# A change to a kernel

A Trainium2 kernel in Tile. Each change is traced through the code before it is run; then its result is given, and at the end why.

## The inputs

From the reference program:

~~~python
kernel_name = 'mk_gps_d4_gnn_r8_c858e6'
~~~

The reference program's inputs, by name, type and shape:

~~~text
x: float32 [1250, 512]
src: int32 [21250]
dst: int32 [21250]
edge_attr_2: float32 [21250, 2]
edge_weight: float32 [21250]
L0_gnn_Wl: float32 [3, 512, 512]
L0_gnn_bl: float32 [3, 512]
L0_gnn_Wr: float32 [3, 512, 512]
L0_gnn_br: float32 [3, 512]
L0_gnn_We: float32 [3, 2, 512]
L0_gnn_att: float32 [3, 512]
L0_gnn_b_out: float32 [3, 512]
L0_gnn_gamma: float32 [3, 512]
L0_gnn_beta: float32 [3, 512]
L0_mix_W_qkv: float32 [512, 1536]
L0_mix_W_out: float32 [512, 512]
L0_mix_b_out: float32 [512]
L0_ffn_gate_w: float32 [1, 512, 8]
L0_ffn_experts: float32 [8, 512, 512]
L1_gnn_W1: float32 [512, 1024]
L1_gnn_att_src1: float32 [4, 256]
L1_gnn_att_dst1: float32 [4, 256]
L1_gnn_b1: float32 [1024]
L1_gnn_W2: float32 [1024, 1024]
L1_gnn_att_src2: float32 [4, 256]
L1_gnn_att_dst2: float32 [4, 256]
L1_gnn_b2: float32 [1024]
L1_gnn_fcW: float32 [1024, 512]
L1_gnn_fcb: float32 [512]
L1_mix_Wq: float32 [512, 512]
L1_mix_Wk: float32 [512, 512]
L1_mix_Wv: float32 [512, 512]
L1_mix_W1: float32 [512, 512]
L1_mix_W2: float32 [512, 512]
L1_ffn_gate_w: float32 [8, 512]
L1_ffn_gate_b: float32 [8]
L1_ffn_sw1: float32 [2, 256, 512]
L1_ffn_sb1: float32 [2, 256]
L1_ffn_sw2: float32 [2, 512, 256]
L1_ffn_sb2: float32 [2, 512]
L1_ffn_rw1: float32 [8, 256, 512]
L1_ffn_rb1: float32 [8, 256]
L1_ffn_rw2: float32 [8, 512, 256]
L1_ffn_rb2: float32 [8, 512]
L2_gnn_W_bases: float32 [512, 256]
L2_gnn_W_comb: float32 [512, 32]
L2_gnn_b_comb: float32 [32]
L2_gnn_conv_bias: float32 [512]
L2_gnn_W_res: float32 [512, 512]
L2_gnn_b_res: float32 [512]
L2_gnn_gamma: float32 [512]
L2_gnn_beta: float32 [512]
L2_mix_W_qkv: float32 [1536, 512]
L2_mix_W_out: float32 [512, 512]
L2_mix_b_out: float32 [512]
L2_ffn_rc_w1: float32 [512, 512, 3]
L2_ffn_rc_b1: float32 [512]
L2_ffn_rc_w2: float32 [10, 512, 3]
L2_ffn_rc_b2: float32 [10]
L2_ffn_sh_w1: float32 [256, 512, 9]
L2_ffn_sh_b1: float32 [256]
L2_ffn_sh_w2: float32 [512, 256, 1]
L2_ffn_sh_b2: float32 [512]
L2_ffn_e_w1: float32 [10, 512, 256]
L2_ffn_e_b1: float32 [10, 256]
L2_ffn_e_w2: float32 [10, 256, 512]
L2_ffn_e_b2: float32 [10, 512]
L2_ffn_ln_g: float32 [512]
L2_ffn_ln_b: float32 [512]
L3_gnn_W: float32 [512, 512]
L3_gnn_b: float32 [512]
L3_mix_w_qkv: float32 [1536, 512]
L3_mix_w_out: float32 [512, 512]
L3_mix_b_out: float32 [512]
L3_ffn_Wg: float32 [512, 32]
L3_ffn_W1: float32 [32, 512, 512]
L3_ffn_b1: float32 [32, 512]
L3_ffn_W2: float32 [32, 512, 512]
L3_ffn_b2: float32 [32, 512]
~~~

## The kernel

This version passes the check below. Parts that the changes do not touch are left out, as marked.

~~~python
from contextlib import ExitStack
import numpy as np
import concourse.bacc as bacc
import concourse.bass as bass
import concourse.tile as tile
from concourse import mybir
from concourse.bass_utils import run_bass_kernel_spmd
F32 = mybir.dt.float32
F32R = mybir.dt.float32r
BF16 = mybir.dt.bfloat16
F16 = mybir.dt.float16
I32 = mybir.dt.int32
U32 = mybir.dt.uint32
U16 = mybir.dt.uint16
AF = mybir.ActivationFunctionType
ALU = mybir.AluOpType
AX = mybir.AxisListType
N = 1250
D = 512
NT = 10
NP = NT * 128
LAST = N - (NT - 1) * 128
E = 21250
# ... lines 24 to 29 stand in the diff
GE = 4
NG = 54
T = NG * GE
BIG = 2.0 ** 100
SLICES = ((0, 512), (512, 512), (1024, 256))
CSL = ((0, 417), (417, 417), (834, 416))
CAP = 98
def rows(t):
    return LAST if t == NT - 1 else 128
class Net:
    def __init__(self, ctx, tc, I):
        self.tc, self.nc, self.I = tc, tc.nc, I
        nc = self.nc
        self.const = ctx.enter_context(tc.tile_pool(name="const", bufs=1))
        self.dram = ctx.enter_context(
            tc.tile_pool(name="dram", bufs=1, space=bass.MemoryType.DRAM))
        self.wp = ctx.enter_context(tc.tile_pool(name="weights", bufs=4))
        self.bp = ctx.enter_context(tc.tile_pool(name="biases", bufs=5))
        self.ps = ctx.enter_context(
            tc.tile_pool(name="psum", bufs=4, space=bass.MemoryType.PSUM))
        self.sm = ctx.enter_context(tc.tile_pool(name="small", bufs=2))
# ... lines 51 to 53 left out
        self.ones = c.tile([128, 128], F32, name="ones")
        nc.vector.memset(self.ones, 1.0)
        ji = c.tile([128, 128], F32, name="iota_free")
        nc.gpsimd.iota(ji, pattern=[[1, 128]], base=0, channel_multiplier=0,
                       allow_small_or_imprecise_dtypes=True)
        self.iota = ji
        pi = c.tile([128, 1], F32, name="iota_part")
        nc.gpsimd.iota(pi, pattern=[[0, 1]], base=0, channel_multiplier=1,
                       allow_small_or_imprecise_dtypes=True)
        self.part = pi
        self.ident = c.tile([128, 128], F32, name="ident")
        nc.vector.tensor_scalar(self.ident, ji, pi, None, op0=ALU.is_equal)
        self.identb = c.tile([128, 128], BF16, name="identb")
        nc.vector.tensor_copy(self.identb, self.ident)
        self.tri = c.tile([128, 128], F32, name="tri")
        nc.vector.tensor_scalar(self.tri, ji, pi, None, op0=ALU.is_gt)
        self.pair = c.tile([128, 128], F32, name="pair")
# ... lines 71 to 76 stand in the diff
            nc.gpsimd.memset(self.heads8[0:64, f, 2 * f:2 * f + 1], 1.0)
            nc.gpsimd.memset(self.heads8[64:128, f, 2 * f + 1:2 * f + 2], 1.0)
        self.rows8 = c.tile([8, 4, 128], F32, name="rows8")
        q = self.tp([8, 4, 128])
        for f in range(4):
            nc.tensor.transpose(q[:, f, :], self.heads8[:, f, :], self.ident)
        nc.vector.tensor_copy(self.rows8, q)
        self.dummy = c.tile([128, NT], F32, name="dummy")
        nc.vector.memset(self.dummy, 0.0)
        nc.vector.tensor_scalar(self.dummy[:, NT - 1:NT], pi, float(LAST), None, op0=ALU.is_ge)
    def mm(self, shape=(128, 512), dt=F32):
        return self.ps.tile(list(shape), dt, tag="mm", name="mm")
    def tp(self, shape, dt=F32):
        return self.ps.tile(list(shape), dt, tag="tp", name="tp")
    def evac(self, out, psum):
        self._evac ^= 1
        if self._evac:
            self.nc.scalar.copy(out, psum)
        else:
            self.nc.vector.tensor_copy(out, psum)
    def weight(self, src, k, n):
        w = self.wp.tile([128, k, n], F32, tag="w", name="w")
        self.nc.sync.dma_start(w, src.rearrange("(k p) n -> p k n", p=128))
        return w
    def rowvec(self, src, n=D):
        b = self.bp.tile([128, n], F32, tag="b", name="b")
        self.nc.sync.dma_start(b, src.unsqueeze(0).to_broadcast([128, n]))
        return b
    def colvec(self, src, k):
        b = self.sm.tile([128, k], F32, tag="cv%d" % k, name="cv")
        self.nc.sync.dma_start(b, src.rearrange("(k p) -> p k", p=128))
        return b
    def transpose_tile(self, dst, src, n=4):
        p = self.tp([128, n, 128])
        for c in range(n):
            self.nc.tensor.transpose(p[:, c, :], src[:, c * 128:(c + 1) * 128], self.ident)
        self.evac(dst, p)
# ... lines 114 to 116 left out
    def nat(self, xT, w, t, k=4, n0=0, n=512):
        p = self.mm([128, n])
        for c in range(k):
            self.nc.tensor.matmul(p, lhsT=xT[:, c, t * 128:(t + 1) * 128],
                                  rhs=w[:, c, n0:n0 + n], start=c == 0, stop=c == k - 1)
        return p
    def feat(self, w, xT, f, s, n, k=4):
        p = self.mm([128, n])
        for c in range(k):
            self.nc.tensor.matmul(p, lhsT=w[:, c, f * 128:(f + 1) * 128],
                                  rhs=xT[:, c, s:s + n], start=c == 0, stop=c == k - 1)
        return p
# ... lines 129 to 143 left out
    def layernorm(self, xn, xnT=None):
# ... lines 145 to 150 left out
    def gather(self, out, table, idx):
        self.nc.gpsimd.indirect_dma_start(
            out=out, out_offset=None, in_=table,
            in_offset=bass.IndirectOffsetOnAxis(ap=idx, axis=0),
            bounds_check=table.shape[0] - 1, oob_is_err=False)
    def scatter(self, table, idx, src, group):
        i = self.nc.gpsimd.indirect_dma_start(
            out=table, out_offset=bass.IndirectOffsetOnAxis(ap=idx, axis=0),
            in_=src, in_offset=None, bounds_check=table.shape[0] - 1, oob_is_err=False)
        self.tc.add_to_no_dep_group(group, i.ins)
        self.tc.declare_no_dep(i.ins, group=group, reason="rows of one group differ")
# ... lines 162 to 165 left out
    def prepare_edges(self):
# ... lines 167 to 177 left out
        with self.tc.tile_pool(name="prep", bufs=1, side="right") as t1:
# ... lines 179 to 197 left out
            tot = t1.tile([128, NB + 2], F32, name="tot")
# ... lines 199 to 203 left out
            before = t1.tile([128, NB], F32, name="before")
            nc.vector.tensor_scalar(before, tot[:, :NB], tot[:, 0:1], -1.0, op0=ALU.subtract,
                                    op1=ALU.mult)
            ni = t1.tile([128, NB], I32, name="ni")
# ... lines 208 to 214 left out
            end = t1.tile([128, NB], F32, name="end")
# ... lines 216 to 221 left out
            oh = t1.tile([NG, NB], F32, name="oh")
# ... lines 223 to 230 left out
            place = t1.tile([NG, 1], F32, name="place")
# ... lines 232 to 324 left out
        with self.tc.tile_pool(name="sort", bufs=1) as p:
# ... lines 326 to 357 left out
            tot = p.tile([128, NB], F32, name="tot")
# ... lines 359 to 361 left out
            base = p.tile([128, NB], F32, name="base")
            nc.vector.tensor_scalar(base, start, 128.0 * GE, -1.0, op0=ALU.mult, op1=ALU.add)
            nc.vector.tensor_tensor(base, base, before, op=ALU.add)
            slot = p.tile([128, EC], F32, name="slot")
            nc.vector.tensor_scalar(slot, ge[:, NB, :], float(1 << 23), None, op0=ALU.mult)
            tmp = p.tile([128, EC], F32, name="tmp")
# ... lines 368 to 392 left out
        with self.tc.tile_pool(name="oh", bufs=2) as p, \
                self.tc.tile_pool(name="oh1", bufs=1) as p1:
            parts = p1.tile([128, T, 3, 4], BF16, name="parts")
            rest = p1.tile([128, T, 4], F32, name="rest")
# ... lines 397 to 433 left out
        with self.tc.tile_pool(name="mean", bufs=1) as p1:
            zero = p1.tile([128, RUN * 2 // 128], F32, name="zero")
# ... lines 436 to 444 left out
            cm = p1.tile([128, NT], F32, name="cm")
# ... lines 446 to 472 left out
        wide = p.tile([128, NP], F16, tag="wide", name="wide", bufs=1)
        nc.gpsimd.iota(wide, pattern=[[1, NP]], base=0, channel_multiplier=0,
                       allow_small_or_imprecise_dtypes=True)
# ... lines 476 to 484 left out
                ohs = p.tile([128, NP], BF16, tag="ohs", name="ohs", bufs=2)
# ... lines 486 to 508 left out
        with self.tc.tile_pool(name="la", bufs=1) as p, \
# ... lines 510 to 564 left out
                den = tmp.tile([8, 512], F32, tag="den", name="den", bufs=1)
# ... lines 566 to 583 left out
    def gatv2(self, cur):
        nc, I = self.nc, self.I
        W = D + 1
        with self.tc.tile_pool(name="gat", bufs=3) as p, \
# ... lines 588 to 654 left out
                def load(g):
                    xl = p.tile([128, GE, W], F32, tag="xl", name="xl", bufs=6)
                    for j in range(GE):
                        t = g * GE + j
                        self.gather(xl[:, j, :], L["tl"][:, :], self.srcI[:, t:t + 1])
                    hl = p.tile([128, 2, D], F32R, tag="hl", name="hl")
                    row = nc.sync.value_load(self.blkI[0:1, g:g + 1], min_val=0,
                                             max_val=(NB - 1) * BN)
                    nc.sync.dma_start(hl[:BN].bitcast(F32), L["tr"][bass.ds(row, BN)])
                    nc.sync.dma_start(hl[BN:].bitcast(F32), L["tr"][NB * BN:])
                    nb = p.tile([128, GE * 128], BF16, tag="nb", name="nb", bufs=4)
                    nc.sync.dma_start(nb, self.nbt[g])
                    s = p.tile([128, GE * 128], F32R, tag="oh", name="oh")
                    nc.sync.dma_start(s[BN:].bitcast(F32),
                                      self.eat[:, g * GE * 128:(g + 1) * GE * 128])
                    G[g] = {"xl": xl, "hl": hl, "nb": nb, "s": s}
# ... lines 671 to 674 left out
                    lg = p.tile([128, GE], F32, tag="lg", name="lg")
# ... lines 676 to 702 left out
                    nc.vector.tensor_tensor(d["lg"], d["lg"], d["xl"][:, :, D], op=ALU.add)
                    nc.vector.tensor_tensor(d["lg"], d["lg"], L["ae"][:, g * GE:(g + 1) * GE],
                                            op=ALU.add)
# ... lines 706 to 717 left out
                    den = p.tile([128, 1], F32, tag="den", name="den", bufs=4)
# ... lines 719 to 770 left out
            def finish(L, k, nxt):
                gb = []
# ... lines 773 to 825 left out
    def layer0_attn(self):
        nc, I = self.nc, self.I
        with self.tc.tile_pool(name="l0", bufs=1) as p:
            xn = p.tile([128, NT, D], F32, name="xn")
            with self.tc.tile_pool(name="edge", bufs=1, side="right") as pe:
                self.edge_pool = pe
                self.prepare_edges()
                with self.tc.tile_pool(name="l0t", bufs=1) as pt:
                    xnT = pt.tile([128, 4, NP], F32, name="xnT")
# ... lines 835 to 845 left out
            self.gatv2(xn)
# ... lines 847 to 859 left out
    def layer0_ffn(self):
        nc, I = self.nc, self.I
        M = N // 8
        RM = NP // 8
        buf = self.dram.tile([8 * RM, D], F32, name="l0moe_in")
        obuf = self.dram.tile([8 * RM, D], F32, name="l0moe_out")
        with self.tc.tile_pool(name="l0f", bufs=1) as p, \
                self.tc.tile_pool(name="l0ft", bufs=2) as tmp:
            g1 = ExitStack()
            pg = g1.enter_context(self.tc.tile_pool(name="l0g", bufs=1))
            xn = p.tile([128, NT, D], F32, name="xn")
            xnT = p.tile([128, 4, NP], F32, name="xnT")
            zero = pg.tile([128, D], F32, name="zero")
# ... lines 873 to 878 stand in the diff
            K = pg.tile([128, NT, 8], F32, name="K")
            nc.vector.memset(K[:, NT - 1, :], 0.0)
            for t in range(NT):
                r = rows(t)
                g = self.nat(xnT, gw, t, n=8)
                nc.vector.tensor_scalar(K[:r, t, :], g[:r], 1e-10, None, op0=ALU.max)
            for it in range(8):
                tot = self.tp([128, NT * 8])
                nc.tensor.matmul(tot, lhsT=self.ones, rhs=K.rearrange("p t e -> p (t e)"),
                                 start=True, stop=True)
                cs = tmp.tile([128, 8], F32, tag="cs", name="cs")
                nc.vector.tensor_reduce(cs, tot.rearrange("p (t e) -> p e t", e=8), AX.X, ALU.add)
                nc.vector.reciprocal(cs, cs)
                nc.vector.tensor_tensor(K, K, cs.unsqueeze(1).to_broadcast([128, NT, 8]),
                                        op=ALU.mult)
                rs = tmp.tile([128, NT], F32, tag="rsum", name="rsum")
                nc.vector.tensor_reduce(rs, K, AX.X, ALU.add)
                nc.vector.tensor_tensor(rs, rs, self.dummy, op=ALU.add)
                nc.vector.reciprocal(rs, rs)
                nc.vector.tensor_tensor(K, K, rs.unsqueeze(2).to_broadcast([128, NT, 8]),
                                        op=ALU.mult)
            KT = pg.tile([8, NP], F32, name="KT")
            for t in range(NT):
                q = self.tp([8, 128])
                nc.tensor.transpose(q, K[:, t, :], self.ident)
                self.evac(KT[:, t * 128:(t + 1) * 128], q)
            work = [KT[:, :N]]
            for i in range(2):
                w = pg.tile([8, N], F32, name="work%d" % i)
                work.append(w)
            cur = 0
            for i in range(0, M, 8):
                m8 = tmp.tile([8, 8], F32, tag="m8", name="m8")
# ... lines 912 to 924 left out
            base = pg.tile([8, 1], F32, name="base")
# ... lines 926 to 941 left out
            place = p.tile([128, NT, 2], F32, name="place")
# ... lines 943 to 955 left out
            putI = p.tile([128, NT, 2], I32, name="putI")
            nc.vector.tensor_copy(putI, place)
            nc.vector.tensor_scalar(place, place, float(8 * RM - 1), None, op0=ALU.min)
            getI = p.tile([128, NT, 2], I32, name="getI")
# ... lines 960 to 992 left out
    def add_scaled(self, t, psum, gate):
        r = rows(t)
        x = self.x[:r, t, :]
        self.nc.vector.scalar_tensor_tensor(x, psum[:r], gate[:r], x, op0=ALU.mult, op1=ALU.add)
    def global_attention(self, xn, xnT, steps):
        nc, I = self.nc, self.I
        with self.tc.tile_pool(name="ga", bufs=3) as big, \
# ... lines 1000 to 1069 left out
        nc, I = self.nc, self.I
        with self.tc.tile_pool(name="al", bufs=2) as p, \
# ... lines 1072 to 1095 left out
        with self.tc.tile_pool(name="lc", bufs=3) as p:
# ... lines 1097 to 1100 left out
                neg = p.tile([128, NP], BF16, tag="neg", name="neg")
# ... lines 1102 to 1108 left out
            neg = p.tile([128, NP], BF16, tag="neg", name="neg", bufs=3)
# ... lines 1110 to 1116 left out
        nc.vector.scalar_tensor_tensor(top, top, 0.2, top, op0=ALU.mult, op1=ALU.max)
# ... lines 1118 to 1122 left out
        nc, I = self.nc, self.I
        names = ["L1_gnn_%s%d" % (n, layer) for n in ("W", "att_src", "att_dst", "b")]
        with self.tc.tile_pool(name="gd", bufs=2) as p, \
# ... lines 1126 to 1133 left out
                top = p.tile([128, NT], F32, tag="top", name="top")
# ... lines 1135 to 1172 left out
    def layer1_attn(self):
        nc, I = self.nc, self.I
        h1 = self.dram.tile([1024, NP], F32, name="h1")
        ntab = self.dram.tile([NP, NP], BF16, name="ntab")
        with ExitStack() as late:
            with self.tc.tile_pool(name="l1a", bufs=1) as p:
                xnT = p.tile([128, 4, NP], F32, name="xnT")
                with self.tc.tile_pool(name="l1b", bufs=1) as pb:
                    xn = pb.tile([128, NT, D], F32, name="xn")
# ... lines 1182 to 1187 left out
                pg = late.enter_context(self.tc.tile_pool(name="l1g", bufs=1, side="right"))
# ... lines 1189 to 1192 left out
                with self.tc.tile_pool(name="l1c", bufs=3) as po:
# ... lines 1194 to 1199 left out
            with self.tc.tile_pool(name="l1d", bufs=1) as p, \
                    self.tc.tile_pool(name="l1e", bufs=2) as po:
                hT = p.tile([128, 8, NP], F32, name="hT")
# ... lines 1203 to 1218 left out
                self.gat_dense(hT, 8, 2, C, ntab, project)
    def top2(self, p, v):
        nc = self.nc
        n = v.shape[1]
        m8 = p.tile([128, 8], F32, tag="m8", name="m8")
        nc.vector.max(m8, v)
        i8 = p.tile([128, 8], U32, tag="i8", name="i8")
        nc.vector.max_index(i8, m8, v)
        f8 = p.tile([128, 8], F32, tag="f8", name="f8")
        nc.vector.tensor_copy(f8, i8)
        oh = []
        for j in range(2):
            o = p.tile([128, n], F32, tag="oh%d" % j, name="oh")
            nc.vector.tensor_scalar(o, self.iota[:, :n], f8[:, j:j + 1], None, op0=ALU.is_equal)
            oh.append(o)
        return m8, f8, oh
    def softmax(self, p, psum, n, bias=None):
        nc = self.nc
        e = p.tile([128, n], F32, tag="sme", name="sme")
        if bias is not None:
            nc.vector.tensor_tensor(e, psum, bias, op=ALU.add)
        else:
            nc.vector.tensor_copy(e, psum)
        m = p.tile([128, 1], F32, tag="smm", name="smm")
        nc.vector.tensor_reduce(m, e, AX.X, ALU.max)
        nc.vector.tensor_scalar(m, m, -1.0, None, op0=ALU.mult)
        z = p.tile([128, 1], F32, tag="smz", name="smz")
        nc.scalar.activation(e, e, AF.Exp, bias=m, accum_out=z)
# ... lines 1247 to 1252 stand in the diff
                self.tc.tile_pool(name="l1ft", bufs=2) as tmp:
            xn = p.tile([128, NT, D], F32, name="xn")
            xnT = p.tile([128, 4, NP], F32, name="xnT")
            self.layernorm(xn, xnT)
# ... lines 1257 to 1281 stand in the diff
                                             AF.Gelu, bias=b[:, f:f + 1])
                return hT
            hs, ws = [], []
            for i in range(2):
                hs.append(hidden(I["L1_ffn_sw1T"][i], I["L1_ffn_sb1"][i]))
                ws.append(self.weight(I["L1_ffn_sw2T"][i], 2, D))
            for t in range(NT):
                ts = slice(t * 128, (t + 1) * 128)
                y = self.mm()
                for i in range(2):
                    for f in range(2):
                        nc.tensor.matmul(y, lhsT=hs[i][:, f, ts], rhs=ws[i][:, f, :],
# ... lines 1294 to 1304 stand in the diff
            xnT = p.tile([128, 4, NP], F32, name="xnT")
            with self.tc.tile_pool(name="l2n", bufs=1) as pn:
                xn = pn.tile([128, NT, D], F32, name="xn")
                self.layernorm(xn, xnT)
            self.linear_attention(
                xnT, I["L2_mix_W_qkvT"], I["L2_mix_W_outT"], I["L2_mix_b_out"], 1.0,
                lambda o, d: nc.vector.tensor_scalar(o, d, 1e-4, None, op0=ALU.max))
            with self.tc.tile_pool(name="egc", bufs=2) as tmp, \
                    self.tc.tile_pool(name="egc1", bufs=1) as p1:
# ... lines 1314 to 1317 left out
                nc.vector.reciprocal(dinv, dinv)
                wb = self.weight(I["L2_gnn_W_bases"], 4, 256)
                wc = self.weight(I["L2_gnn_W_comb"], 4, 32)
                wr = self.weight(I["L2_gnn_W_res"], 4, D)
                bc = self.rowvec(I["L2_gnn_b_comb"], 32)
                b1 = self.rowvec(I["L2_gnn_conv_bias"])
# ... lines 1324 to 1326 left out
                for t in range(NT):
                    nc.vector.tensor_scalar(bases[:, t, :], self.nat(xnT, wb, t, n=256),
                                            dinv[:, t:t + 1], None, op0=ALU.mult)
                    nc.vector.tensor_tensor(comb[:, t, :], self.nat(xnT, wc, t, n=32), bc,
                                            op=ALU.add)
                out = p1.tile([128, NT, D], F32, name="out")
                for t in range(NT):
                    o = out[:, t, :]
                    nc.vector.tensor_tensor(o, self.nat(xnT, wr, t), b1, op=ALU.add)
# ... lines 1336 to 1359 left out
    def layer2_ffn(self):
        nc, I = self.nc, self.I
        with self.tc.tile_pool(name="l2f", bufs=1) as p:
# ... lines 1363 to 1366 left out
            xT = xp[:, :, 4:4 + NP]
            self.layernorm(z, xT)
# ... lines 1369 to 1375 left out
            nc.vector.memset(sh[:, :, N:], 0.0)
            lgT = p.tile([10, NP], F32, name="lgT")
            nc.vector.memset(lgT[:, N:], 0.0)
            with self.tc.tile_pool(name="l2c", bufs=2) as cp, \
                    self.tc.tile_pool(name="l2c1", bufs=1) as cp1:
                b1 = self.colvec(I["L2_ffn_rc_b1"], 4)
                rc = cp1.tile([128, 4, N + 2], F32, name="rc")
                nc.vector.memset(rc[:, :, 0:1], 0.0)
                nc.vector.memset(rc[:, :, N + 1:], 0.0)
                for f in range(4):
                    w = cp.tile([128, 12, 128], F32, tag="cw", name="cw")
                    nc.sync.dma_start(w, I["L2_ffn_rc_w1p"][f])
                    for s, n in CSL:
                        y = self.mm([128, n])
                        conv(y, w, xp, 3, 3, s, n)
                        nc.scalar.activation(rc[:, f, 1 + s:1 + s + n], y, AF.Gelu,
                                             bias=b1[:, f:f + 1])
                w = cp1.tile([128, 12, 10], F32, name="rw2")
                nc.sync.dma_start(w, I["L2_ffn_rc_w2p"])
                rb2 = cp1.tile([10, 1], F32, name="rb2")
                nc.sync.dma_start(rb2, I["L2_ffn_rc_b2"].unsqueeze(1))
                for s, n in CSL:
# ... lines 1398 to 1403 stand in the diff
                    nc.sync.dma_start(w, I["L2_ffn_sh_w1p"][f])
                    for s, n in CSL:
# ... lines 1406 to 1414 stand in the diff
            ws = self.weight(I["L2_ffn_sh_w2T"], 2, D)
# ... lines 1416 to 1466 stand in the diff
                for t in range(NT):
                    c = z[:, t, :]
                    nc.vector.tensor_scalar(c, c, mv[:, t, 0:1], rs[:, t:t + 1],
                                            op0=ALU.subtract, op1=ALU.mult)
                    nc.gpsimd.tensor_tensor(c, c, ga, op=ALU.mult)
                    nc.gpsimd.tensor_tensor(c, c, be, op=ALU.add)
                    self.add_to_x(t, c)
    def layer3_attn(self):
        nc, I = self.nc, self.I
        with self.tc.tile_pool(name="l3", bufs=1) as p:
            xnT = p.tile([128, 4, NP], F32, name="xnT")
            with self.tc.tile_pool(name="l3n", bufs=1) as pn:
                xn = pn.tile([128, NT, D], F32, name="xn")
                self.layernorm(xn, xnT)
            th = self.dram.tile([NP, D], F32, name="gcn_h")
            H = self.dram.tile([NP, D], F32, name="gcn_sum")
            with self.tc.tile_pool(name="gcn", bufs=2) as tmp:
# ... lines 1484 to 1490 left out
                nc.vector.reciprocal(dinv, dinv)
                nc.vector.tensor_tensor(dinv, dinv, pos, op=ALU.mult)
                w = self.weight(I["L3_gnn_W"], 4, D)
                for t in range(NT):
                    o = tmp.tile([128, D], F32, tag="o", name="o")
                    nc.vector.tensor_scalar(o, self.nat(xnT, w, t), dinv[:, t:t + 1], None,
# ... lines 1497 to 1503 left out
                for g in range(NG):
                    next(steps, None)
                    y = self.tp([128, D])
                    for j in range(GE):
# ... lines 1508 to 1510 left out
                        oh = tmp.tile([128, 128], F32, tag="oh", name="oh", bufs=4)
# ... lines 1512 to 1522 left out
            with self.tc.tile_pool(name="gcno", bufs=3) as tmp:
# ... lines 1524 to 1530 left out
    def layer3_ffn(self):
        nc, I = self.nc, self.I
        NE, ROWS = 32, 32 * CAP
        buf = self.dram.tile([ROWS, D], F32, name="moe_in")
        obuf = self.dram.tile([ROWS, D], F32, name="moe_out")
        with self.tc.tile_pool(name="l3f", bufs=1) as p, \
                self.tc.tile_pool(name="l3ft", bufs=3) as tmp:
            zero = p.tile([128, ROWS * D // 1024], F32, name="zero")
            nc.gpsimd.memset(zero, 0.0)
            flat = buf.rearrange("(a r) d -> a (r d)", a=8)
            for a in range(8):
                nc.scalar.dma_start(flat[a].rearrange("(p b) -> p b", p=128), zero)
            xn = p.tile([128, NT, D], F32, name="xn")
# ... lines 1544 to 1546 left out
            with self.tc.tile_pool(name="l3r", bufs=1) as pr:
                xnT = pr.tile([128, 4, NP], F32, name="xnT")
# ... lines 1549 to 1552 left out
                for t in range(NT):
                    pb = self.softmax(tmp, self.nat(xnT, wg, t, n=NE), NE)
                    m8, f8, oh = self.top2(tmp, pb)
# ... lines 1556 to 1560 left out
                    both = tmp.tile([128, NE], F32, tag="both", name="both")
                    nc.vector.tensor_tensor(both, oh[0], oh[1], op=ALU.add)
                    rank = self.tp([128, NE])
# ... lines 1564 to 1583 left out
            b1 = p.tile([128, NE, 4], F32, name="b1")
            nc.sync.dma_start(b1, I["L3_ffn_b1p"])
            for e in range(NE):
                w1 = self.weight(I["L3_ffn_W1"][e], 4, D)
                w2 = self.weight(I["L3_ffn_W2"][e], 4, D)
                b2 = self.rowvec(I["L3_ffn_b2"][e])
                er = slice(e * CAP, (e + 1) * CAP)
                xe = tmp.tile([CAP, D], F32, tag="xe", name="xe")
                nc.sync.dma_start(xe, buf[er, :])
                xT = tmp.tile([128, 4, CAP], F32, tag="xT", name="xT")
# ... lines 1594 to 1598 left out
                hT = tmp.tile([128, 4, CAP], F32, tag="hT", name="hT")
                for f in range(4):
                    nc.scalar.activation(hT[:, f, :], self.feat(w1, xT, f, 0, CAP), AF.Relu,
                                         bias=b1[:, e, f:f + 1])
# ... lines 1603 to 1616 left out
            nc.vector.tensor_tensor(w0, w0, some.unsqueeze(2).to_broadcast([128, NT, 2]),
                                    op=ALU.mult)
            for t in range(NT):
                self.add_scaled(t, xn[:, t, :], none[:, t:t + 1])
                for j in range(2):
                    g = tmp.tile([128, D], F32, tag="g", name="g", bufs=4)
                    self.gather(g, obuf[:, :], destI[:, t, j:j + 1])
                    self.add_scaled(t, g, w0[:, t, j:j + 1])
def layout(inputs):
    a = {k: np.asarray(v) for k, v in inputs.items()}
    n = 128 * EC
    src, dst = np.zeros(n, np.int32), np.full(n, 4096, np.int32)
    src[:E], dst[:E] = a.pop("src"), a.pop("dst")
    src[E:E2] = dst[E:E2] = np.arange(N)
    edata = np.zeros((n, 4), np.float32)
    edata[:E, 0:2] = a.pop("edge_attr_2")
    edata[:E, 2] = 1.0
    edata[:E, 3] = a.pop("edge_weight")
    edata[E:E2, 3] = 1.0
    a["src2"], a["dst2"] = src.reshape(128, EC), dst.reshape(128, EC)
    a["edata"] = edata.reshape(128, EC, 4)
    bits = np.zeros((E + RUN + 1, 6), np.int32)
    bits[:E, 0], bits[:E, 1] = src[:E], dst[:E]
    bits[:E, 2:6] = edata[:E].view(np.int32)
    a["etab"] = bits
    dst1 = np.full(128 * ED + 1, 4096, np.int32)
    dst1[:E] = dst[:E]
    a["dst1"], a["dst1n"] = dst1[:-1].reshape(128, ED), dst1[1:].reshape(128, ED)
    for name in ("L1_mix_Wq", "L1_mix_Wk", "L1_mix_Wv", "L1_mix_W1", "L1_mix_W2",
# ... lines 1646 to 1651 stand in the diff
                          .transpose(2, 3, 1, 0).reshape(128, 12, 10))
    a["L2_ffn_sh_w1p"] = (a.pop("L2_ffn_sh_w1").reshape(2, 128, 4, 128, 9)
                          .transpose(0, 3, 4, 2, 1).reshape(2, 128, 36, 128))
    a["L2_ffn_sh_w2T"] = a.pop("L2_ffn_sh_w2")[:, :, 0].T
    a["L3_ffn_b1p"] = a.pop("L3_ffn_b1").reshape(32, 4, 128).transpose(2, 0, 1)
    return {k: np.ascontiguousarray(v) for k, v in a.items()}
def kernel(**inputs):
    arrays = layout(inputs)
    nc = bacc.Bacc("TRN2", target_bir_lowering=False, num_devices=1)
    I = {k: nc.dram_tensor(k, v.shape, mybir.dt.from_np(v.dtype), kind="ExternalInput").ap()
         for k, v in arrays.items()}
    out = nc.dram_tensor("out", (N, D), F32, kind="ExternalOutput").ap()
    with tile.TileContext(nc) as tc, ExitStack() as ctx:
# ... lines 1665 to 1668 left out
        net.count_pool = net.count_ctx.enter_context(
            tc.tile_pool(name="count", bufs=1, side="right"))
# ... lines 1671 to 1680 left out
~~~

## The check

Each version is built for the chip and then run in the instruction-level simulator with its race detector on. The run must end, and the outputs must be finite and agree with the reference within bounds. A version can fail by a data race, a semaphore race, a deadlock, NaN or inf, wrong values, a read of memory that it has not written, or a refusal by the build. The simulator fills memory that was never written with NaN and refuses most reads of bytes that still belong to an earlier tile. Tile gives a tile its slot at its first write; tiles of one tag take their slots in the order in which the code first writes them, while other ready work may be reordered; a deadlock over slots is found when the kernel is built.

## Change 1, to the kernel above

~~~diff
--- before.py
+++ after.py
@@ -24,6 +24,7 @@
 E2 = E + N
 EC = 176
 ED = 168
+RT = 29
 RUN = 512
 BN = 120
 NB = 11
@@ -71,6 +72,8 @@
         nc.vector.memset(self.pair, 0.0)
         nc.vector.memset(self.pair[0:64, 0:64], 1.0)
         nc.vector.memset(self.pair[64:128, 64:128], 1.0)
+        self.rin = self.dram.tile([RT * 128, D], F32, name="routed_in")
+        self.rout = self.dram.tile([RT * 128, D], F32, name="routed_out")
         self.heads8 = c.tile([128, 4, 8], F32, name="heads8")
         nc.gpsimd.memset(self.heads8, 0.0)
         for f in range(4):
@@ -873,6 +876,10 @@
             nc.gpsimd.memset(zero, 0.0)
             for t in range(NT):
                 nc.scalar.dma_start(buf[t * 128:(t + 1) * 128, :], zero)
+            for t in range(RT):
+                nc.scalar.dma_start(self.rin[t * 128:(t + 1) * 128, :], zero)
+                if t >= (2 * N + 8 * 127) // 128:
+                    nc.scalar.dma_start(self.rout[t * 128:(t + 1) * 128, :], zero)
             self.layernorm(xn, xnT)
             gw = pg.tile([128, 4, 8], F32, name="gw")
             nc.sync.dma_start(gw, I["L0_ffn_gate_w"][0].rearrange("(k p) n -> p k n", p=128))
@@ -1247,6 +1254,128 @@
         nc.vector.reciprocal(z, z)
         nc.vector.tensor_scalar(e, e, z, None, op0=ALU.mult)
         return e
+    def top2_all(self, p, v):
+        nc = self.nc
+        n = v.shape[2]
+        back = p.tile([128, n], F32, name="back")
+        nc.vector.tensor_scalar(back, self.iota[:, :n], -1.0, float(n), op0=ALU.mult,
+                                op1=ALU.add)
+        def wide(x):
+            return x.unsqueeze(2).to_broadcast([128, NT, n])
+        ms, ohs = [], []
+        for j in range(2):
+            m = p.tile([128, NT], F32, name="top%d" % j)
+            nc.vector.tensor_reduce(m, v, AX.X, ALU.max)
+            c = p.tile([128, NT, n], F32, name="cand%d" % j)
+            nc.vector.tensor_tensor(c, v, wide(m), op=ALU.is_equal)
+            nc.vector.tensor_tensor(c, c, back.unsqueeze(1).to_broadcast([128, NT, n]),
+                                    op=ALU.mult)
+            cm = p.tile([128, NT], F32, name="candm%d" % j)
+            nc.vector.tensor_reduce(cm, c, AX.X, ALU.max)
+            oh = p.tile([128, NT, n], F32, name="oh%d" % j)
+            nc.vector.tensor_tensor(oh, c, wide(cm), op=ALU.is_equal)
+            ms.append(m)
+            ohs.append(oh)
+            if j == 0:
+                rest = p.tile([128, NT, n], F32, name="rest")
+                nc.vector.scalar_tensor_tensor(rest, oh, -BIG, v, op0=ALU.mult, op1=ALU.add)
+                v = rest
+        return ms, ohs
+    def route(self, p, ohs, rows_in):
+        nc = self.nc
+        n = ohs[0].shape[2]
+        both = p.tile([128, NT, n], F32, name="both")
+        nc.vector.tensor_tensor(both, ohs[0], ohs[1], op=ALU.add)
+        real = p.tile([128, NT], F32, name="real")
+        nc.vector.tensor_scalar(real, self.dummy, -1.0, 1.0, op0=ALU.mult, op1=ALU.add)
+        nc.vector.tensor_tensor(both, both, real.unsqueeze(2).to_broadcast([128, NT, n]),
+                                op=ALU.mult)
+        flat = both.rearrange("p t e -> p (t e)")
+        rank = self.tp([128, NT, n])
+        nc.tensor.matmul(rank.rearrange("p t e -> p (t e)"), lhsT=self.tri, rhs=flat,
+                         start=True, stop=True)
+        tot = self.tp([128, NT, n])
+        nc.tensor.matmul(tot.rearrange("p t e -> p (t e)"), lhsT=self.ones, rhs=flat,
+                         start=True, stop=True)
+        pre = p.tile([128, NT + 1, n], F32, name="pre")
+        nc.vector.memset(pre[:, 0, :], 0.0)
+        for t in range(NT):
+            nc.vector.tensor_tensor(pre[:, t + 1, :], pre[:, t, :], tot[:, t, :], op=ALU.add)
+        ni = p.tile([128, n], I32, name="ni")
+        nc.vector.tensor_copy(ni, pre[:, NT, :])
+        nc.vector.tensor_scalar(ni, ni, 127, None, op0=ALU.add)
+        nc.vector.tensor_scalar(ni, ni, 7, None, op0=ALU.arith_shift_right)
+        tiles = p.tile([128, n], F32, name="tiles")
+        nc.vector.tensor_copy(tiles, ni)
+        end = p.tile([128, n], F32, name="end")
+        nc.vector.tensor_tensor_scan(end, self.ones[:, :n], tiles, 0.0, op0=ALU.mult,
+                                     op1=ALU.add)
+        start = p.tile([128, n], F32, name="start")
+        nc.vector.tensor_tensor(start, end, tiles, op=ALU.subtract)
+        base = p.tile([128, n], F32, name="base")
+        nc.vector.tensor_scalar(base, start, 128.0, None, op0=ALU.mult)
+        place = p.tile([128, NT, n], F32, name="place")
+        nc.vector.tensor_tensor(place, pre[:, :NT, :], rank, op=ALU.add)
+        nc.vector.tensor_tensor(place, place, base.unsqueeze(1).to_broadcast([128, NT, n]),
+                                op=ALU.add)
+        slot = p.tile([128, NT, 2], F32, name="slot")
+        prod = p.tile([128, NT, n], F32, name="prod")
+        for j in range(2):
+            nc.vector.tensor_tensor(prod, place, ohs[j], op=ALU.mult)
+            nc.vector.tensor_reduce(slot[:, :, j], prod, AX.X, ALU.add)
+        nc.vector.scalar_tensor_tensor(slot, self.dummy.unsqueeze(2).to_broadcast([128, NT, 2]),
+                                       65536.0, slot, op0=ALU.mult, op1=ALU.add)
+        putI = p.tile([128, NT, 2], I32, name="putI")
+        nc.vector.tensor_copy(putI, slot)
+        nc.vector.tensor_scalar(slot, slot, float(RT * 128 - 1), None, op0=ALU.min)
+        getI = p.tile([128, NT, 2], I32, name="getI")
+        nc.vector.tensor_copy(getI, slot)
+        for t in range(NT):
+            for j in range(2):
+                self.scatter(self.rin, putI[:, t, j:j + 1], rows_in[:, t, :], "routed")
+        expert = p.tile([1, RT], F32, name="expert")
+        nc.vector.memset(expert, 0.0)
+        for e in range(1, n):
+            nc.vector.scalar_tensor_tensor(expert, self.iota[:1, :RT], start[:1, e:e + 1],
+                                           expert, op0=ALU.is_ge, op1=ALU.add)
+        rowI = p.tile([1, RT], I32, name="rowI")
+        nc.vector.tensor_scalar(expert, expert, 128.0, None, op0=ALU.mult)
+        nc.vector.tensor_copy(rowI, expert)
+        return rowI, getI
+    def experts(self, table, n, rowI, act):
+        nc = self.nc
+        ntiles = (2 * N + n * 127) // 128
+        with self.tc.tile_pool(name="ex", bufs=2) as p, \
+                self.tc.manual_schedule(engines={mybir.EngineType.SP}):
+            def load(i):
+                xe = p.tile([128, D], F32, tag="xe", name="xe", bufs=4)
+                nc.sync.dma_start(xe, self.rin[i * 128:(i + 1) * 128, :])
+                row = nc.sync.value_load(rowI[0:1, i:i + 1], min_val=0, max_val=(n - 1) * 128)
+                w = p.tile([128, 2050], F32, tag="w", name="w", bufs=4)
+                nc.sync.dma_start(w, table[bass.ds(row, 128), :])
+                return xe, w
+            ahead = [load(i) for i in range(3)]
+            for i in range(ntiles):
+                xe, w = ahead.pop(0)
+                if i + 3 < ntiles:
+                    ahead.append(load(i + 3))
+                xT = p.tile([128, 4, 128], F32, tag="xT", name="xT")
+                self.transpose_tile(xT, xe)
+                hT = p.tile([128, 2, 128], F32, tag="hT", name="hT")
+                for f in range(2):
+                    y = self.mm([128, 128])
+                    for c in range(4):
+                        nc.tensor.matmul(y, lhsT=w[:, c * 256 + f * 128:c * 256 + f * 128 + 128],
+                                         rhs=xT[:, c, :], start=c == 0, stop=c == 3)
+                    act(p, hT[:, f, :], y, w[:, 2048 + f:2049 + f])
+                y = self.mm()
+                for f in range(2):
+                    nc.tensor.matmul(y, lhsT=hT[:, f, :],
+                                     rhs=w[:, 1024 + f * 512:1536 + f * 512],
+                                     start=f == 0, stop=f == 1)
+                o = p.tile([128, D], F32, tag="o", name="o")
+                self.evac(o, y)
+                nc.scalar.dma_start(self.rout[i * 128:(i + 1) * 128, :], o)
     def layer1_ffn(self):
         nc, I = self.nc, self.I
         with self.tc.tile_pool(name="l1f", bufs=1) as p, \
@@ -1257,25 +1386,46 @@
             gw = p.tile([128, 4, 8], F32, name="gw")
             nc.sync.dma_start(gw, I["L1_ffn_gate_wT"].rearrange("(k p) n -> p k n", p=128))
             gb = self.rowvec(I["L1_ffn_gate_b"], 8)
-            cw = p.tile([128, NT, 8], F32, name="cw")
-            cwT = p.tile([10, NP], F32, name="cwT")
-            nc.vector.memset(cwT, 1.0)
             b2 = p.tile([10, D], F32, name="b2")
             nc.sync.dma_start(b2[:8, :], I["L1_ffn_rb2"])
             nc.sync.dma_start(b2[8:10, :], I["L1_ffn_sb2"])
-            for t in range(NT):
-                pr = self.softmax(tmp, self.nat(xnT, gw, t, n=8), 8, gb)
-                m8, f8, oh = self.top2(tmp, pr)
-                nc.vector.tensor_scalar(cw[:, t, :], oh[0], m8[:, 0:1], None, op0=ALU.mult)
-                nc.vector.scalar_tensor_tensor(cw[:, t, :], oh[1], m8[:, 1:2], cw[:, t, :],
-                                               op0=ALU.mult, op1=ALU.add)
-                q = self.tp([8, 128])
-                nc.tensor.transpose(q, cw[:, t, :], self.ident)
-                self.evac(cwT[:8, t * 128:(t + 1) * 128], q)
+            lg = self.tp([128, NT, 8])
+            for t in range(NT):
+                for c in range(4):
+                    nc.tensor.matmul(lg[:, t, :], lhsT=xnT[:, c, t * 128:(t + 1) * 128],
+                                     rhs=gw[:, c, :], start=c == 0, stop=c == 3)
+            pr = p.tile([128, NT, 8], F32, name="pr")
+            nc.vector.tensor_tensor(pr, lg, gb.unsqueeze(1).to_broadcast([128, NT, 8]),
+                                    op=ALU.add)
+            m = p.tile([128, NT], F32, name="m")
+            nc.vector.tensor_reduce(m, pr, AX.X, ALU.max)
+            nc.vector.tensor_tensor(pr, pr, m.unsqueeze(2).to_broadcast([128, NT, 8]),
+                                    op=ALU.subtract)
+            nc.scalar.activation(pr, pr, AF.Exp)
+            nc.vector.tensor_reduce(m, pr, AX.X, ALU.add)
+            nc.vector.reciprocal(m, m)
+            nc.vector.tensor_tensor(pr, pr, m.unsqueeze(2).to_broadcast([128, NT, 8]),
+                                    op=ALU.mult)
+            ms, ohs = self.top2_all(p, pr)
+            rowI, getI = self.route(p, ohs, xn)
+            cw = p.tile([128, NT, 8], F32, name="cw")
+            nc.vector.tensor_tensor(cw, ohs[0], ms[0].unsqueeze(2).to_broadcast([128, NT, 8]),
+                                    op=ALU.mult)
+            nc.vector.tensor_tensor(pr, ohs[1], ms[1].unsqueeze(2).to_broadcast([128, NT, 8]),
+                                    op=ALU.mult)
+            nc.vector.tensor_tensor(cw, cw, pr, op=ALU.add)
+            cwT = p.tile([10, NP], F32, name="cwT")
+            nc.vector.memset(cwT, 1.0)
+            for s, n in SLICES:
+                q = self.tp([8, n])
+                for i in range(n // 128):
+                    nc.tensor.transpose(q[:, i * 128:(i + 1) * 128], cw[:, s // 128 + i, :],
+                                        self.ident)
+                self.evac(cwT[:8, s:s + n], q)
             def hidden(w1, b1):
                 w = self.weight(w1, 4, 256)
                 b = self.colvec(b1, 2)
-                hT = tmp.tile([128, 2, NP], F32, tag="hT", name="hT", bufs=3)
+                hT = tmp.tile([128, 2, NP], F32, tag="hT", name="hT")
                 for f in range(2):
                     for s, n in SLICES:
                         nc.scalar.activation(hT[:, f, s:s + n], self.feat(w, xnT, f, s, n),
@@ -1294,11 +1444,13 @@
                                          start=i + f == 0, stop=False)
                 nc.tensor.matmul(y, lhsT=cwT[:, ts], rhs=b2, start=False, stop=True)
                 self.add_to_x(t, y)
-            for e in range(8):
-                hT = hidden(I["L1_ffn_rw1T"][e], I["L1_ffn_rb1"][e])
-                w = self.weight(I["L1_ffn_rw2T"][e], 2, D)
-                for t in range(NT):
-                    self.add_scaled(t, self.nat(hT, w, t, k=2), cw[:, t, e:e + 1])
+            self.experts(I["L1_ffn_table"], 8, rowI,
+                         lambda p, h, y, b: nc.scalar.activation(h, y, AF.Gelu, bias=b))
+            for t in range(NT):
+                for j in range(2):
+                    g = tmp.tile([128, D], F32, tag="g", name="g", bufs=4)
+                    self.gather(g, self.rout[:, :], getI[:, t, j:j + 1])
+                    self.add_scaled(t, g, ms[j][:, t:t + 1])
     def layer2_attn(self):
         nc, I = self.nc, self.I
         with self.tc.tile_pool(name="l2", bufs=1) as p:
@@ -1398,6 +1550,36 @@
                     y = self.mm([10, n])
                     conv(y, w, rc, 3, 0, s, n)
                     nc.vector.tensor_scalar(lgT[:, s:s + n], y, rb2, None, op0=ALU.add)
+                q = self.tp([128, NT, 10])
+                for t in range(NT):
+                    nc.tensor.transpose(q[:, t, :], lgT[:, t * 128:(t + 1) * 128],
+                                        self.ident[:10, :10])
+                lg = p.tile([128, NT, 10], F32, name="lg")
+                nc.vector.tensor_copy(lg, q)
+                ms, ohs = self.top2_all(p, lg)
+                rowI, getI = self.route(p, ohs, z)
+                ev = p.tile([128, NT, 2], F32, name="ev")
+                nc.vector.memset(ev[:, :, 0], 1.0)
+                nc.vector.tensor_tensor(ev[:, :, 1], ms[1], ms[0], op=ALU.subtract)
+                nc.scalar.activation(ev[:, :, 1], ev[:, :, 1], AF.Exp)
+                den = p.tile([128, NT], F32, name="den")
+                nc.vector.tensor_scalar(den, ev[:, :, 1], 1.0, None, op0=ALU.add)
+                nc.vector.reciprocal(den, den)
+                nc.vector.tensor_tensor(ev, ev, den.unsqueeze(2).to_broadcast([128, NT, 2]),
+                                        op=ALU.mult)
+                for j in range(2):
+                    nc.vector.tensor_tensor(ohs[j], ohs[j],
+                                            ev[:, :, j:j + 1].to_broadcast([128, NT, 10]),
+                                            op=ALU.mult)
+                nc.vector.tensor_tensor(lg, ohs[0], ohs[1], op=ALU.add)
+                gT = p.tile([11, NP], F32, name="gT")
+                nc.vector.memset(gT, 1.0)
+                for s, n in SLICES:
+                    q = self.tp([10, n])
+                    for i in range(n // 128):
+                        nc.tensor.transpose(q[:, i * 128:(i + 1) * 128], lg[:, s // 128 + i, :],
+                                            self.ident)
+                    self.evac(gT[:10, s:s + n], q)
                 sb1 = self.colvec(I["L2_ffn_sh_b1"], 2)
                 for f in range(2):
                     w = cp.tile([128, 36, 128], F32, tag="cw", name="cw")
@@ -1406,9 +1588,6 @@
                         y = self.mm([128, n])
                         conv(y, w, xp, 9, 0, s, n)
                         nc.scalar.activation(sh[:, f, s:s + n], y, AF.Silu, bias=sb1[:, f:f + 1])
-            gates = p.tile([128, NT, 10], F32, name="gates")
-            gT = p.tile([11, NP], F32, name="gT")
-            nc.vector.memset(gT, 1.0)
             b2 = p.tile([11, D], F32, name="b2")
             nc.sync.dma_start(b2[:10, :], I["L2_ffn_e_b2"])
             nc.sync.dma_start(b2[10:11, :], I["L2_ffn_sh_b2"].unsqueeze(0))
@@ -1416,51 +1595,26 @@
             with self.tc.tile_pool(name="l2ft", bufs=2) as tmp:
                 for t in range(NT):
                     ts = slice(t * 128, (t + 1) * 128)
-                    q = self.tp([128, 10])
-                    nc.tensor.transpose(q, lgT[:, ts], self.ident[:10, :10])
-                    lg = tmp.tile([128, 10], F32, tag="lg", name="lg")
-                    nc.vector.tensor_copy(lg, q)
-                    m8, f8, oh = self.top2(tmp, lg)
-                    neg = tmp.tile([128, 1], F32, tag="neg", name="neg")
-                    nc.vector.tensor_scalar(neg, m8[:, 0:1], -1.0, None, op0=ALU.mult)
-                    ev = tmp.tile([128, 2], F32, tag="ev", name="ev")
-                    tot = tmp.tile([128, 1], F32, tag="tot", name="tot")
-                    nc.scalar.activation(ev, m8[:, 0:2], AF.Exp, bias=neg, accum_out=tot)
-                    nc.vector.reciprocal(tot, tot)
-                    nc.vector.tensor_scalar(ev, ev, tot, None, op0=ALU.mult)
-                    nc.vector.tensor_scalar(gates[:, t, :], oh[0], ev[:, 0:1], None, op0=ALU.mult)
-                    nc.vector.scalar_tensor_tensor(gates[:, t, :], oh[1], ev[:, 1:2],
-                                                   gates[:, t, :], op0=ALU.mult,
-                                                   op1=ALU.add)
-                    q = self.tp([10, 128])
-                    nc.tensor.transpose(q, gates[:, t, :], self.ident)
-                    self.evac(gT[:10, ts], q)
                     y = self.mm()
                     for f in range(2):
                         nc.tensor.matmul(y, lhsT=sh[:, f, ts], rhs=ws[:, f, :],
                                          start=f == 0, stop=False)
                     nc.tensor.matmul(y, lhsT=gT[:, ts], rhs=b2, start=False, stop=True)
                     nc.vector.tensor_tensor(z[:, t, :], z[:, t, :], y, op=ALU.add)
-                for e in range(10):
-                    w1 = self.weight(I["L2_ffn_e_w1"][e], 4, 256)
-                    b1 = self.colvec(I["L2_ffn_e_b1"][e], 2)
-                    w2 = self.weight(I["L2_ffn_e_w2"][e], 2, D)
-                    hT = tmp.tile([128, 2, NP], F32, tag="hT", name="hT")
-                    for f in range(2):
-                        for s, n in SLICES:
-                            y = self.feat(w1, xT, f, s, n)
-                            m = tmp.tile([128, 512], F32, tag="m", name="m")
-                            r = tmp.tile([128, 512], F32, tag="r", name="r")
-                            nc.vector.tensor_scalar(m[:, :n], y, b1[:, f:f + 1], 0.0,
-                                                    op0=ALU.add, op1=ALU.min)
-                            nc.scalar.activation(r[:, :n], y, AF.Relu, bias=b1[:, f:f + 1])
-                            nc.scalar.activation(m[:, :n], m[:, :n], AF.Exp)
-                            nc.vector.scalar_tensor_tensor(hT[:, f, s:s + n], m[:, :n], -1.0,
-                                                           r[:, :n], op0=ALU.add, op1=ALU.add)
-                    for t in range(NT):
-                        nc.vector.scalar_tensor_tensor(z[:, t, :], self.nat(hT, w2, t, k=2),
-                                                       gates[:, t, e:e + 1], z[:, t, :],
-                                                       op0=ALU.mult, op1=ALU.add)
+                def elu(ep, h, y, b):
+                    m = ep.tile([128, 128], F32, tag="m", name="m")
+                    nc.vector.tensor_scalar(m, y, b, 0.0, op0=ALU.add, op1=ALU.min)
+                    r = ep.tile([128, 128], F32, tag="r", name="r")
+                    nc.scalar.activation(r, y, AF.Relu, bias=b)
+                    nc.scalar.activation(m, m, AF.Exp)
+                    nc.vector.scalar_tensor_tensor(h, m, -1.0, r, op0=ALU.add, op1=ALU.add)
+                self.experts(I["L2_ffn_table"], 10, rowI, elu)
+                for t in range(NT):
+                    for j in range(2):
+                        g = tmp.tile([128, D], F32, tag="g", name="g", bufs=4)
+                        self.gather(g, self.rout[:, :], getI[:, t, j:j + 1])
+                        nc.vector.scalar_tensor_tensor(z[:, t, :], g, ev[:, t, j:j + 1],
+                                                       z[:, t, :], op0=ALU.mult, op1=ALU.add)
                 ga = self.rowvec(I["L2_ffn_ln_g"])
                 be = self.rowvec(I["L2_ffn_ln_b"])
                 mv, rs = self.stats(z)
@@ -1646,6 +1800,14 @@
                  "L1_ffn_gate_w", "L1_ffn_sw1", "L1_ffn_sw2", "L1_ffn_rw1", "L1_ffn_rw2",
                  "L2_mix_W_qkv", "L2_mix_W_out", "L3_mix_w_qkv", "L3_mix_w_out"):
         a[name + "T"] = np.swapaxes(a.pop(name), -1, -2)
+    def table(w1, b1, w2):
+        n = len(w1)
+        rows = [w1.reshape(n, 4, 128, 256).transpose(0, 2, 1, 3).reshape(n, 128, 1024),
+                w2.reshape(n, 2, 128, D).transpose(0, 2, 1, 3).reshape(n, 128, 1024),
+                b1.reshape(n, 2, 128).transpose(0, 2, 1)]
+        return np.concatenate(rows, 2).reshape(n * 128, 2050)
+    a["L1_ffn_table"] = table(a.pop("L1_ffn_rw1T"), a.pop("L1_ffn_rb1"), a.pop("L1_ffn_rw2T"))
+    a["L2_ffn_table"] = table(a.pop("L2_ffn_e_w1"), a.pop("L2_ffn_e_b1"), a.pop("L2_ffn_e_w2"))
     a["L2_ffn_rc_w1p"] = (a.pop("L2_ffn_rc_w1").reshape(4, 128, 4, 128, 3)
                           .transpose(0, 3, 4, 2, 1).reshape(4, 128, 12, 128))
     a["L2_ffn_rc_w2p"] = (a.pop("L2_ffn_rc_w2").reshape(10, 4, 128, 3)
~~~

### Trace

1. Hunks in order.
   - `RT = 29` is a tile count.
   - `self.rin`, `self.rout`: DRAM tiles of 29*128 = 3712 rows, pool `dram`.
   - layer0_ffn: 29 zero DMAs to `rin`, and zero DMAs to `rout` for the last tiles.
   - New `top2_all`, `route`, `experts`: small tiles in the caller's bufs=1 pool, PSUM tag `tp`, scatter group "routed", pool `ex` with tags xe, w (bufs=4), xT, hT, o.
   - layer1_ffn: batched gate logits in one `tp` bank, `cwT` built by slices, `hT` bufs 3 to 2, expert loop replaced.
   - layer2_ffn: batched gating inside the `l2c` scope, `gT` moved there, expert loop replaced by `elu`, `experts` and gathers.
   - layout: `L1_ffn_table` and `L2_ffn_table`, with 2050 columns.

2. Do 29 tiles suffice? The sum of ceil(n_e/128) is at most (2500 + 127n)/128. For n=8, 3516//128 = 27; for n=10, 3770//128 = 29. `ntiles` uses the same expression, so the largest count equals RT and every used tile is computed.

3. Are all gathered `rout` rows written? In layer 1 `experts` writes tiles 0..26. The condition `t >= (2 * N + 8 * 127) // 128` zeroes t = 27 and 28. Dummy rows get slot + 65536, clamped by `float(RT * 128 - 1)` to 3711, in tile 28: zeros in layer 1, computed in layer 2. `rin` is zeroed in all 29 tiles, so padding rows within an expert's last tile are zero in layer 1 and zero or old finite rows in layer 2. No NaN enters by this route.

4. `top2_all`, n=8: `back` = 8,7,...,1, always positive. `c = (v == m) * back`, `cm = max(c)`, and `oh = (c == cm)` is one-hot on the first maximal index. Second trip: `rest = oh * -BIG + v`. Where oh is 0 this is v exactly; elsewhere it is about -1.27e30, finite. Even if the second maximum is negative, the comparison yields 1 and `back` at least 1. Ties resolve to distinct experts.

5. `route`: `tri` is 1 where free index > partition, so the matmul gives the count of earlier rows. `pre[:, t+1] = pre[:, t] + tot[:, t]` starts from the memset slice. Dummy rows are removed from `both` by `real`. Trial: counts 300, 0, 130 give (n+127)>>7 = 3, 0, 2; the scan of ones*state + tiles gives end 3, 3, 5, and start 0, 3, 3. Bases are 0, 384, 384, so no two real rows share a slot. Each vector instruction has at most one PSUM input (`tot` or `rank`). The integers are small enough for the fp32 ALU.

6. Tile to expert: `expert += (iota >= start_e)` for e from 1. With the trial starts, tile 2 gives 0, and tile 3 gives 1+1 = 2, skipping the empty expert. Tiles past the end give at most n-1. `rowI` is at most (n-1)*128, matching `max_val`, and `bass.ds(row, 128)` stays inside n*128 rows.

7. Scatter duplicates: the Trainium skill requires unique indices within one indirect DMA. Within a (t, j) scatter, slots of the same expert differ by rank and different experts have disjoint ranges. Dummies carry at least 65536, beyond `bounds_check`, and are dropped since `oob_is_err=False`. Between j=0 and j=1 a row uses two experts, so those differ too. The no-dep claim holds inside one layer.

8. Both layers use group "routed". Can a layer 2 scatter overtake a layer 1 scatter? Layer 1 reads `self.rin[i * 128:...]` after the layer 1 scatters (read after write, since those reads are outside the group). Layer 2 scatters must wait for these reads (write after read). The full-table extent of a scatter makes every load a neighbour, so scatter, load, scatter is a chain of waits. The zeroing DMAs are outside the group as well. `rout` likewise: layer 1 gathers read the whole table, so layer 2 stores wait.

9. PSUM groups in `lg`: ten groups at disjoint 8-column ranges in one bank, each four matmuls with start at c==0. The Trainium skill on PSUM says the first matmul's start clears the bank's written bits but not its data. Groups are written one after another, and matmuls start and complete in program order; t=1's start comes after t=0's stop, so no open sum is cut. Could the scheduler interleave them? They all write one bank of one tile, `lg`, and Tile keeps such matmuls in queue order; nothing printed moves one group into another. `q` of [8, 512] fp32 is 2048 bytes, exactly one bank. `rank` and `tot` take two of four `tp` slots.

10. `cwT` is memset to 1.0 over ten partitions first, then `cwT[:8, ...]` is replaced for 512, 512 and 256 columns = 1280. Rows 8 and 9 stay 1. `gT` is the same with 11 rows. `lg` in layer 2 is rewritten with the weighted one-hots after `route` has read them; these are tracked same-tile accesses.

11. `experts` slots: three loads are ahead; at i=0 load(3) takes the fourth slot of xe and w. At i=1 load(4) needs slot 0, freed by tile 0's matmuls, already issued. At the end no load beyond ntiles-1 occurs. SP order is code order under `manual_schedule`; each SP wait is on earlier work, such as compute or the scatters, and the scatters need no later SP DMA. Whether `manual_schedule` is used in passing lines cannot be seen; the gatv2 lines with the same `value_load` form stand next to omitted ones. No cycle is found. hT with bufs=2 holds exactly the two `hidden` results.

12. Table layout: w1 as (n,128,4,256) puts chunk c, column f*128 at c*256+f*128; w2 as (n,128,2,512) begins at 1024+f*512; biases are at 2048+f. These match the reads. Contraction: y is [hidden 128, tokens 128], the bias is per partition, then hT as lhsT gives [tokens, 512]. The second bias remains in the gate-times-b2 matmul in both layers. The popped names have no remaining printed reader.

13. `elu`: min(y+b, 0) goes through exp, minus 1, plus relu(y+b): unchanged maths. Layer 2 routes `z`, whose transpose `xT` fed the old loop through the same `layernorm(z, xT)`. The later `z` addition waits for the scatter's read. The gates: ev = (1, exp(m1-m0))/sum equals the old softmax over two.

14. Space, layer 1: ex = 32800+8192+4096+2048+4096 = 51232 bytes; tmp = 20480+8192 = 28672; xn, xnT, cwT, b2 = 48128; small tiles about 5000; base x, wp, bp, const about 68500 (x taken as 20480). That is about 201500 of about 212800. Layer 2: tmp and ex about 61500, p about 69000, base 68500: about 199000. Omitted tiles prevent a full total, but the printed part fits.

15. Operand forms: `self.scatter(self.rin, ...)` passes the tile itself while gathers pass `[:, :]`. Existing scatter calls are left out; a `.shape` exists on tiles, and other instructions take tiles directly. Integer add and shift on `ni` are vector instructions on a 32-bit tile; the skill gives fp32 ALU arithmetic, exact here, and raw-bit shifts. Nothing refuses them.

16. No fault is found. The riskiest new access is the scatter into `rin` with its group shared between layers; it is closed by the loads `self.rin[i * 128:(i + 1) * 128, :]` lying outside the group and between the two layers' scatters. Remaining risk lies in total SBUF space and in unseen builder behaviour. The forecast is a pass.

Verdict before the run: it passes the check (chance of passing: 77 in 100).

### Result

The version passed the check. It also gave the right result on a Trainium2 chip.

## Why change 1 passed

A near version produced NaN or inf:

~~~text
NonfiniteError: routed_out_90 has 15360 nan elements, 23.4375% of the runs that the gather moves
~~~

From that version to this one:

~~~diff
--- before.py
+++ after.py
@@ -879,4 +879,6 @@
             for t in range(RT):
                 nc.scalar.dma_start(self.rin[t * 128:(t + 1) * 128, :], zero)
+                if t >= (2 * N + 8 * 127) // 128:
+                    nc.scalar.dma_start(self.rout[t * 128:(t + 1) * 128, :], zero)
             self.layernorm(xn, xnT)
             gw = pg.tile([128, 4, 8], F32, name="gw")
~~~

The easiest place to break is the gather from `self.rout` in layer 1. `experts` with n=8 computes `(2 * N + n * 127) // 128` = 3516 // 128 = 27 tiles, so it stores rows 0 to 3455. The 30 dummy rows of the last node tile (128 - 98) get 65536 added and are clamped by `float(RT * 128 - 1)` to row 3711, in tile 28. Only `if t >= (2 * N + 8 * 127) // 128:` with its DMA writes tiles 27 and 28 before that gather.

The near version lacks exactly those lines. Its message counts 15360 NaN elements: 30 rows of 512, which is 23.4375% of the 128 * 512 = 65536 that one gather moves. That ties it to the dummy rows.

Layer 2 with n=10 computes 3770 // 128 = 29 tiles, so tile 28 is stored before its gathers.

The deciding rule is the checker's, from the message: a gather may not move NaN from memory never written, even where the result is dropped. In layer 1 `add_scaled` uses `gate[:r]` and `psum[:r]` with r=98, so those rows never reach `self.x`. Harm on a chip from the near version is therefore unlikely (not run).

The trace in hindsight. The forecast was right. Step 3 decided it: it put the clamped dummy rows at 3711 in tile 28, and found them zeroed for layer 1 and computed for layer 2, as the near run confirms. Step 16 ranked the shared scatter group as riskiest, while the near version broke at the place step 3 had closed. Step 8 rested on a guess about how a scatter's extent is tracked, step 14 on a partial space sum, step 11 on `manual_schedule` and step 15 on left-out scatter calls. The pass settles build, space and deadlock; the right result on the chip agrees with the scatter ordering without proving it.

To carry over. When a change clamps unused indices to the last row of a scratch table that two phases share, compute each phase's written extent and check that the clamp row is written before the first gather, even if the gathered row is dropped.
